# A change to a kernel

A Trainium2 kernel in raw Bass. Each change is traced through the code before it is run; then its result is given, and at the end why.

## The inputs

From the reference program:

~~~python
kernel_name = 'mk_rec_standalone_d1_rec_r8_ecd686'
_drawn_inputs = setup_inputs
def setup_inputs(seed: int=0):
    np.random.seed(seed)
    _w = jnp.asarray
    def _rec_inputs():
        import jax
        import jax.numpy as jnp
        _rk = jax.random.key(seed)
        r_x = jax.random.randint(jax.random.fold_in(_rk, 1), (2500,), 0, 2500, jnp.int32)
        return r_x
    r_x = _rec_inputs()
    def _L0_rec_setup():
        import jax, jax.numpy as jnp
        import numpy as np
        N_NODES = 2500
        N_EDGES = 40000
        D_EMB = 1024
        N_HID = 1024
        N_CLASS = 40
        def _spmm(row, col, val, x):
            msg = val[:, None] * x[col]
            return jax.ops.segment_sum(msg, row, num_segments=N_NODES)
        def _ngcf_layer(row, col, val, x, W1, W2):
            support = _spmm(row, col, val, x)
            return support @ W1 + support * x @ W2
        key = jax.random.key(seed)
        ks = jax.random.split(key, 10)
        x = jnp.arange(N_NODES, dtype=jnp.int64)
        edge_row = jax.random.randint(ks[0], (N_EDGES,), 0, N_NODES, dtype=jnp.int32)
        edge_col = jax.random.randint(ks[1], (N_EDGES,), 0, N_NODES, dtype=jnp.int32)
        edge_val = jax.random.uniform(ks[2], (N_EDGES,), dtype=jnp.float32)
        emb = jax.random.normal(ks[3], (N_NODES, D_EMB), dtype=jnp.float32) * 0.02
        s1 = 1.0 / np.sqrt(D_EMB)
        s2 = 1.0 / np.sqrt(N_HID)
        W1a = jax.random.normal(ks[4], (D_EMB, N_HID), dtype=jnp.float32) * s1
        W2a = jax.random.normal(ks[5], (D_EMB, N_HID), dtype=jnp.float32) * s1
        W1h = jax.random.normal(ks[6], (D_EMB, N_HID), dtype=jnp.float32) * s1
        W2h = jax.random.normal(ks[7], (D_EMB, N_HID), dtype=jnp.float32) * s1
        W1o = jax.random.normal(ks[8], (N_HID, N_CLASS), dtype=jnp.float32) * s2
        W2o = jax.random.normal(ks[9], (N_HID, N_CLASS), dtype=jnp.float32) * s2
        return {'x': x, 'edge_row': edge_row, 'edge_col': edge_col, 'edge_val': edge_val, 'emb': emb, 'W1a': W1a, 'W2a': W2a, 'W1h': W1h, 'W2h': W2h, 'W1o': W1o, 'W2o': W2o}
    _L0_rec_all = _L0_rec_setup()
    _L0_rec_in = {k: v for k, v in _L0_rec_all.items() if k in ('edge_row', 'edge_col', 'edge_val', 'emb', 'W1a', 'W2a', 'W1h', 'W2h', 'W1o', 'W2o')}
    del _L0_rec_all
    return {'r_x': r_x, 'L0_rec_edge_row': _L0_rec_in['edge_row'], 'L0_rec_edge_col': _L0_rec_in['edge_col'], 'L0_rec_edge_val': _L0_rec_in['edge_val'], 'L0_rec_emb': _L0_rec_in['emb'], 'L0_rec_W1a': _L0_rec_in['W1a'], 'L0_rec_W2a': _L0_rec_in['W2a'], 'L0_rec_W1h': _L0_rec_in['W1h'], 'L0_rec_W2h': _L0_rec_in['W2h'], 'L0_rec_W1o': _L0_rec_in['W1o'], 'L0_rec_W2o': _L0_rec_in['W2o']}
def setup_inputs(seed=0):
    import zlib
    import numpy as np
    out = dict(_drawn_inputs(seed))
    spreads = {}
    factors = {'L0_rec_edge_val': 4.305,
     'L0_rec_emb': 3.361,
     'L0_rec_W1h': 3.345,
     'L0_rec_W2h': 8.0,
     'L0_rec_W2o': 8.0}
    for name, (base, spread) in spreads.items():
        noise = np.random.default_rng([zlib.crc32(name.encode()), seed]).standard_normal(out[name].shape)
        drawn = base * np.exp(spread * noise) if base else spread * noise
        out[name] = jnp.asarray(drawn.astype(out[name].dtype))
    for name, factor in factors.items():
        out[name] = (out[name] * factor).astype(out[name].dtype)
    return out
~~~

## The kernel

This version passes the check below. Lines that stand in the diff are not repeated here, as marked.

~~~python
from contextlib import ExitStack
import concourse.bass as bass
from concourse import mybir
DT = mybir.dt
F32, F32R, I32, BF16, F16 = DT.float32, DT.float32r, DT.int32, DT.bfloat16, DT.float16
ALU = mybir.AluOpType
ACT = mybir.ActivationFunctionType
AXIS = mybir.AxisListType
P = 128
N_NODES, N_EDGES, D, N_CLASS = 2500, 40000, 1024, 40
M = 125
BINS = N_NODES // M
EP = 125
EJ = N_EDGES // EP
# ... lines 15 to 23 stand in the diff
GROUP = 8
COL_MID = N_NODES // 2
UNITS = (KC, KC // 2)
TURN = ({0: [0, 1], 1: [2], 2: [3], 3: [4], 4: [5], 5: [6], 6: [7]}, {0: [0, 1], 3: [2], 4: [3]})
CONVERT = ({0: [0, 1], 2: [2], 3: [3], 4: [4], 5: [5], 6: [6], 7: [7]}, {2: [0], 3: [1], 6: [2], 7: [3]})
MULTIPLY = ({1: [0], 2: [1], 3: [2], 4: [3], 5: [4], 6: [5], 7: [6, 7]}, {4: [0], 5: [1], 7: [2, 3]})
STARTS, EXTRAS = 0, 32
MAX_PAIR = PAIRS - 1
def ngcf_kernel(nc, edge_row, edge_col, edge_val, emb, w1h, w2h, w1o, w2o, out):
    h2 = nc.dram_tensor("h2", (N_NODES, D), F32, kind="Internal").ap()
    sources = [emb, h2]
    source_blocks = [t.rearrange("(b p) d -> b p d", p=M) for t in sources]
    h2_blocks = source_blocks[1]
    with ExitStack() as ctx:
        def sb(name, shape, dt):
# ... lines 39 to 54 stand in the diff
            edge = bin_sb("edge", [P, 8, EJ], F32)
            edge_16 = bin_sb("edge_16", [P, N_FIELDS + 1, EJ], F16)
            hot_hi = bin_sb("hot_hi", [P, 2, GROUP, TILES], F16)
            hot_place = bin_sb("hot_place", [P, P, GROUP], F16)
            hot_lo = bin_sb("hot_lo", [P, 2, N_FIELDS, P, GROUP], F16)
            iota_place = bin_sb("iota_place", [P, P, GROUP], F16)
            iota_hi = bin_sb("iota_hi", [P, TILES], F16)
            lower = bin_sb("lower", [P, P], F32)
            ones = bin_sb("ones", [P, P], F32)
            bin_stat = bin_sb("bin_stat", [P, 6, BINS], F32)
            bin_int = bin_sb("bin_int", [P, BINS], I32)
        e_row_i, e_col_i = edge[0:EP, 0].bitcast(I32), edge[0:EP, 1].bitcast(I32)
        e_pos_i, e_tmp_i = e_row_i, e_col_i
        e_val, e_rowf, e_bin, e_ind, e_scan, e_tmp = (edge[0:EP, n] for n in range(2, 8))
# ... lines 69 to 89 stand in the diff
        edges_in, consts_ready, counts_ready, base_ready = (
# ... lines 91 to 104 stand in the diff
        turned, conv_hi_ready, conv_lo_ready = both("turned"), both("conv_hi_ready"), sem("conv_lo_ready")
        unit_done, out_ready = both("unit_done"), both("out_ready")
        h2_stored = sem("h2_stored")
        soft_step, exp_ready, ln_ready, result_ready, stored = (
            sem("soft_step"), sem("exp_ready"), sem("ln_ready"), sem("result_ready"), sem("stored"))
        def bin_bounds(eng, b):
            first = eng.value_load(table[0:1, bass.ds(STARTS + b, 1)], min_val=0, max_val=MAX_PAIR)
# ... lines 112 to 118 stand in the diff
            with eng.If(lo < hi):
                with eng.Fori(lo, hi) as i:
                    pair(i.with_bounds(min_val=1, max_val=MAX_PAIR))
        def unit_chunks(layer, u):
            size = KC // UNITS[layer]
            return range(u * size, (u + 1) * size)
        def turned_unit(layer, u):
            n = 2 * KC // UNITS[layer]
            return ps[:, T_BANK + u % 2, 0:n * P].rearrange("p (s m) -> p s m", s=n)[:, :, 0:M]
        block_ctx = ctx.enter_context(nc.Block())
        @block_ctx.sync
        def _(sp):
            sp.dma_start(e_row_i, edge_row.rearrange("(p j) -> p j", p=EP)).then_inc(edges_in, 16)
# ... lines 132 to 150 stand in the diff
            sp.wait_ge(stored, 16)
        @block_ctx.gpsimd
        def _(pool):
            nc.gpsimd.iota(iota_row[:], pattern=[[1, P]], base=0, channel_multiplier=0,
                           allow_small_or_imprecise_dtypes=True).then_inc(consts_ready, 1)
            nc.gpsimd.iota(iota_place[:], pattern=[[1, P], [0, GROUP]], base=0, channel_multiplier=0,
                           allow_small_or_imprecise_dtypes=True).then_inc(consts_ready, 1)
            nc.gpsimd.iota(iota_hi[:], pattern=[[1, TILES]], base=0, channel_multiplier=0,
                           allow_small_or_imprecise_dtypes=True).then_inc(consts_ready, 1)
            nc.gpsimd.memset(ones[:], 1.0).then_inc(consts_ready, 1)
            pool.wait_ge(consts_ready, 4)
            nc.gpsimd.affine_select(out=lower[:], in_=ones[:], compare_op=ALU.is_gt, fill=0.0, base=0,
                                    pattern=[[1, P]], channel_multiplier=-1).then_inc(consts_ready, 1)
            nc.gpsimd.affine_select(out=ident[:], in_=ones[:], compare_op=ALU.is_equal, fill=0.0, base=0,
# ... lines 165 to 171 stand in the diff
            for layer in LAYERS:
# ... lines 173 to 214 stand in the diff
                    q = w * UNITS[layer] + u
                    act.wait_ge(turned[layer], q + 1)
                    if not isinstance(q, int) or q >= 2:
                        act.wait_ge(unit_done[layer], q - 1)
                    nc.scalar.activation((conv_hi, conv_f32)[layer][:, u % 2, :, 0:M], turned_unit(layer, u),
                                         ACT.Copy).then_inc(conv_hi_ready[layer], 1)
                def finish(w):
                    act.wait_ge(unit_done[layer], (w + 1) * UNITS[layer])
                    if layer == 0:
                        if not isinstance(w, int) or w >= 1:
                            act.wait_ge(h2_stored, w * 16)
                        nc.scalar.activation(h_out, ps[0:M, OUT_BANK:OUT_BANK + 2, :].rearrange("p n d -> p (n d)"),
                                             ACT.Relu).then_inc(out_ready[layer], 1)
                    else:
                        nc.scalar.activation(logits[:, bass.ds(w, 1), :].rearrange("p o k -> p (o k)"),
                                             ps[0:M, OUT_BANK, 0:N_CLASS], ACT.Copy).then_inc(out_ready[layer], 1)
                def store(w):
                    if layer == 0:
                        act.wait_ge(out_ready[layer], w + 1)
# ... lines 234 to 240 stand in the diff
                        support, ps[0:M, SUM_BANK[1 - parity]:SUM_BANK[1 - parity] + 2, :].rearrange("p n d -> p (n d)"),
                        ACT.Copy).then_inc(support_ready[layer], 1)
                def step(b, parity, sums=True, multiplies=True):
                    w = b - 1
                    later = not isinstance(b, int) or b >= 2
                    if sums:
                        first, extra = bin_bounds(act, b)
                        pair(first)
                    end = first if sums else total_pairs(act)
                    for c in range(KC):
                        if sums:
                            portion(act, first, extra, c, pair)
                        if multiplies:
                            if c == 0:
                                leave(b, parity, end, later)
                            for u in CONVERT[layer].get(c, []):
                                convert(w, u)
                            if c == 0 and later:
                                finish(w - 1)
                            if c == 1 and later:
                                store(w - 1)
                    if multiplies and sums:
                        load_block(b)
                if layer == 1:
                    act.wait_ge(h2_stored, 16 * BINS)
                load_block(0)
                step(0, 0, multiplies=False)
                step(1, 1)
                with act.Fori(2, BINS, 2) as b:
                    b = b.with_bounds(min_val=2, max_val=BINS - 2)
                    step(b, 0)
                    step(b + 1, 1)
                step(BINS, 0, sums=False)
                finish(BINS - 1)
                store(BINS - 1)
            act.wait_ge(soft_step, 2)
            nc.scalar.activation(exps, logits, ACT.Exp).then_inc(exp_ready, 1)
            act.wait_ge(soft_step, 3)
            nc.scalar.activation(stat[0:M, 1, :], stat[0:M, 0, :], ACT.Ln).then_inc(ln_ready, 1)
        @block_ctx.vector
        def _(dve):
            steps = [0]
            def then(ins):
                steps[0] += 1
# ... lines 285 to 291 stand in the diff
                if k < 2:
                    then(nc.vector.tensor_tensor(e_val, e_val, fields_bf[:, k], ALU.subtract))
            nc.vector.tensor_scalar(e_colc, e_col_i, -float(COL_MID), None, ALU.add)
            then(nc.vector.tensor_copy(e_rowf, e_row_i))
            then(nc.vector.tensor_scalar(e_bin, e_rowf, float(M), None, ALU.is_ge))
            for b in range(2, BINS):
                then(nc.vector.scalar_tensor_tensor(out=e_bin, in0=e_rowf, scalar=float(M * b), in1=e_bin,
                                                    op0=ALU.is_ge, op1=ALU.add))
            then(nc.vector.scalar_tensor_tensor(out=e_rloc, in0=e_bin, scalar=-float(M), in1=e_rowf,
                                                op0=ALU.mult, op1=ALU.add))
            then(nc.vector.memset(e_rank, 0.0))
            count = bin_stat[0:EP, 0, :]
            dve.wait_ge(consts_ready, 6)
            ones_row = ones[0:EP, 0:1].broadcast_to([EP, EJ])
            for b in range(BINS):
                then(nc.vector.tensor_scalar(e_ind, e_bin, float(b), None, ALU.is_equal))
                then(nc.vector.tensor_tensor_scan(e_scan, ones_row, e_ind, 0.0, ALU.mult, ALU.add))
                nc.vector.tensor_copy(count[:, b:b + 1], e_scan[:, EJ - 1:EJ])
                then(nc.vector.tensor_tensor(e_tmp, e_ind, e_scan, ALU.mult))
                then(nc.vector.tensor_tensor(e_rank, e_rank, e_tmp, ALU.add))
            dve.sem_inc(counts_ready, 1)
            dve.wait_ge(base_ready, 1)
            base = ps[0:EP, BASE_BANK, 0:BINS]
            totals = ps[:, BASE_BANK, 64:64 + BINS]
            pairs, incl, first, last = (bin_stat[:, k, :] for k in range(1, 5))
            off = bin_stat[0:EP, 5, :]
            then(nc.vector.tensor_scalar(bin_int[:], totals, float(PAIR - 1), None, ALU.add))
            then(nc.vector.tensor_scalar(bin_int[:], bin_int[:], 8, None, ALU.logical_shift_right))
# ... lines 320 to 327 stand in the diff
            nc.vector.tensor_copy(table[:, STARTS + BINS:STARTS + BINS + 1], incl[:, BINS - 1:BINS])
            then(nc.vector.tensor_scalar(table[:, EXTRAS:EXTRAS + BINS], last, -1.0, None, ALU.add))
            then(nc.vector.scalar_tensor_tensor(out=off, in0=first[0:EP], scalar=float(PAIR), in1=base,
                                                op0=ALU.mult, op1=ALU.add))
            then(nc.vector.tensor_scalar(off, off, -1.0, None, ALU.add))
            for b in range(BINS):
                then(nc.vector.tensor_scalar(e_tmp, e_bin, float(b), off[:, b:b + 1], ALU.is_equal, ALU.mult))
                then(nc.vector.tensor_tensor(e_rank, e_rank, e_tmp, ALU.add))
            then(nc.vector.tensor_copy(e_pos_i, e_rank))
            then(nc.vector.tensor_scalar(e_tmp_i, e_pos_i, 7, None, ALU.logical_shift_right))
            then(nc.vector.tensor_copy(e_hi, e_tmp_i))
            then(nc.vector.tensor_scalar(e_tmp_i, e_pos_i, TILE - 1, None, ALU.bitwise_and))
            then(nc.vector.tensor_copy(e_lo, e_tmp_i))
            def hots(g, s, free):
                if free:
                    dve.wait_ge(hot_used, g - 1)
                if not isinstance(g, int) or g >= 1:
                    dve.wait_ge(hot_ready, g)
                columns = bass.ds(g * GROUP, GROUP)
                def by_place(values):
                    return values.unsqueeze(1).broadcast_to([EP, P, GROUP])
                nc.vector.tensor_tensor(hot_place[0:EP], iota_place[0:EP], by_place(e_lo[:, columns]),
                                        ALU.is_equal).then_inc(place_ready, 1)
                for u in range(GROUP):
                    nc.vector.tensor_scalar(hot_hi[0:EP, s, u, :], iota_hi[0:EP, :], e_hi[:, bass.ds(g * GROUP + u, 1)],
                                            None, ALU.is_equal)
                dve.wait_ge(place_ready, g + 1)
                for f in range(N_FIELDS):
                    to = hot_lo[0:EP, s, f]
                    last = nc.vector.tensor_tensor(
                        to.bitcast(BF16) if f < 3 else to, hot_place[0:EP],
                        by_place((fields_bf[:, f] if f < 3 else fields_f16[:, f - 3])[:, columns]), ALU.mult)
                last.then_inc(hot_ready, 1)
            for g in range(2):
                hots(g, g % 2, False)
            with dve.Fori(2, EJ // GROUP, 2) as g:
                g = g.with_bounds(min_val=2, max_val=EJ // GROUP - 2)
                for u in range(2):
                    hots(g + u, u, True)
            dve.wait_ge(hot_used, EJ // GROUP)
            slot_field = [ps[:, FIELD_BANK + f, 0:TILES] for f in range(N_FIELDS)]
            then(nc.vector.tensor_copy(slot_val[:], slot_field[0]))
# ... lines 370 to 389 stand in the diff
                    dve.wait_ge(conv_hi_ready[layer], w * UNITS[layer] + u + 1)
                    nc.vector.tensor_tensor(conv_lo[:, u % 2, :, 0:M], turned_unit(layer, u),
                                            conv_hi[:, u % 2, :, 0:M].bitcast(F32),
                                            ALU.subtract).then_inc(conv_lo_ready, 1)
                def step(b, parity, sums=True, multiplies=True):
                    if sums:
                        first, extra = bin_bounds(dve, b)
                        pair(first)
                    for c in range(KC):
                        if sums:
                            portion(dve, first, extra, c, pair)
                        if multiplies:
                            if c == 0:
                                dve.wait_ge(support_ready[layer], b)
                                dve.wait_ge(block_in[layer], b * 16)
                                nc.vector.tensor_tensor(block, support, block, ALU.mult
                                                        ).then_inc(product_ready[layer], 1)
                            if layer == 0:
                                for u in CONVERT[layer].get(c, []):
                                    convert(b - 1, u)
                if layer == 0:
                    dve.wait_ge(dve_step, steps[0])
                    dve.wait_ge(slots_ready, 1)
                step(0, 0, multiplies=False)
                step(1, 1)
                with dve.Fori(2, BINS, 2) as b:
                    b = b.with_bounds(min_val=2, max_val=BINS - 2)
                    step(b, 0)
                    step(b + 1, 1)
                step(BINS, 0, sums=False)
            dve.wait_ge(out_ready[1], BINS)
            maxima = stat[0:M, 0, :]
            nc.vector.tensor_reduce(maxima, logits, AXIS.X, ALU.max).then_inc(soft_step, 1)
            dve.wait_ge(soft_step, 1)
            nc.vector.tensor_tensor(logits, logits, maxima.unsqueeze(2).broadcast_to([M, BINS, N_CLASS]),
                                    ALU.subtract).then_inc(soft_step, 1)
            dve.wait_ge(exp_ready, 1)
            nc.vector.tensor_reduce(maxima, exps, AXIS.X, ALU.add).then_inc(soft_step, 1)
            dve.wait_ge(ln_ready, 1)
            nc.vector.tensor_tensor(logits, logits, stat[0:M, 1, :].unsqueeze(2).broadcast_to([M, BINS, N_CLASS]),
                                    ALU.subtract).then_inc(result_ready, 1)
        @block_ctx.tensor
        def _(pe):
            pe.wait_ge(consts_ready, 6)
            pe.wait_ge(counts_ready, 1)
            nc.tensor.matmul(ps[0:EP, BASE_BANK, 0:BINS], lower[0:EP, 0:EP], bin_stat[0:EP, 0, :], start=True, stop=True)
            nc.tensor.matmul(ps[:, BASE_BANK, 64:64 + BINS], ones[0:EP, :], bin_stat[0:EP, 0, :],
                             start=True, stop=True).then_inc(base_ready, 1)
            def scatter(g, s, first):
                pe.wait_ge(hot_ready, g + 1)
                for u in range(GROUP):
                    for f in range(N_FIELDS):
                        hot = hot_lo[0:EP, s, f, :, u]
                        last = nc.tensor.matmul(ps[:, FIELD_BANK + f, 0:TILES], hot.bitcast(BF16) if f < 3 else hot,
                                                hot_hi[0:EP, s, u, :], start=first and u == 0, stop=True,
                                                skip_group_check=True)
                last.then_inc(hot_used, 1)
            for g in range(2):
                scatter(g, g % 2, g == 0)
            with pe.Fori(2, EJ // GROUP, 2) as g:
                for u in range(2):
# ... lines 451 to 458 stand in the diff
                        for part in (msg_hi, msg_lo):
                            for n in range(2):
                                last = nc.tensor.matmul(
                                    ps[:, SUM_BANK[parity] + n, :], row_hot[:, s, :],
                                    part[:, bass.ds(slot + s, 1), n * HALF:(n + 1) * HALF].rearrange("p o d -> p (o d)"),
                                    start=start and s == 0 and part is msg_hi, stop=True, skip_group_check=True)
                        last.then_inc(slot_free[layer], 1)
                conv_ready = (conv_lo_ready, conv_hi_ready[1])[layer]
                def turn(w, u):
                    q = w * UNITS[layer] + u
                    if not isinstance(q, int) or q >= 2:
                        pe.wait_ge(conv_ready, q - 1)
                    for k, (c, rows) in enumerate((c, rows) for c in unit_chunks(layer, u) for rows in (support, block)):
                        last = nc.tensor.transpose(ps[:, T_BANK + u % 2, k * P:k * P + M],
                                                   rows[:, c * P:(c + 1) * P], ident[0:M, 0:M])
                    last.then_inc(turned[layer], 1)
                def multiply(w, u):
                    pe.wait_ge(conv_ready, w * UNITS[layer] + u + 1)
                    if u == 0 and (not isinstance(w, int) or w >= 1):
                        pe.wait_ge(out_ready[layer], w)
                    for k, (c, of) in enumerate((c, of) for c in unit_chunks(layer, u) for of in range(2)):
                        if layer == 0:
                            hi, lo = conv_hi[:, u % 2, k, 0:M], conv_lo[:, u % 2, k, 0:M]
                            for x, y in ((hi, w_hi), (hi, w_lo), (lo, w_hi)):
                                for n in range(2):
                                    last = nc.tensor.matmul(
                                        ps[0:M, OUT_BANK + n, :], x, y[:, of * KC + c, n * HALF:(n + 1) * HALF],
                                        start=c == 0 and of == 0 and x is hi and y is w_hi, stop=True, skip_group_check=True)
                        else:
                            last = nc.tensor.matmul(ps[0:M, OUT_BANK, 0:N_CLASS], conv_f32[:, u % 2, k, 0:M],
                                                    w_out[:, of, c, :], start=c == 0 and of == 0, stop=True,
                                                    skip_group_check=True)
                    last.then_inc(unit_done[layer], 1)
                def step(b, parity, sums=True, multiplies=True):
                    if sums:
                        first, extra = bin_bounds(pe, b)
                        if not isinstance(b, int) or b >= 2:
                            pe.wait_ge(support_ready[layer], b - 1)
                        pair(first, parity, True)
                    for c in range(KC):
                        if sums:
                            portion(pe, first, extra, c, lambda i: pair(i, parity, False))
                        if multiplies:
                            if c == 0:
                                pe.wait_ge(support_ready[layer], b)
                                pe.wait_ge(product_ready[layer], b)
                            for u in MULTIPLY[layer].get(c, []):
                                multiply(b - 1, u)
                            for u in TURN[layer].get(c, []):
                                turn(b - 1, u)
                if layer == 0:
                    pe.wait_ge(w_lo_ready, 2 * KC)
                else:
                    pe.wait_ge(w_out_in, 32)
                step(0, 0, multiplies=False)
                step(1, 1)
                with pe.Fori(2, BINS, 2) as b:
                    b = b.with_bounds(min_val=2, max_val=BINS - 2)
                    step(b, 0)
                    step(b + 1, 1)
                step(BINS, 0, sums=False)
_INS = ["L0_rec_edge_row", "L0_rec_edge_col", "L0_rec_edge_val", "L0_rec_emb",
        "L0_rec_W1h", "L0_rec_W2h", "L0_rec_W1o", "L0_rec_W2o"]
def kernel(**inputs):
    import numpy as np
    import concourse.bacc as bacc
    from concourse.bass_utils import run_bass_kernel_spmd
    nc = bacc.Bacc("TRN2", target_bir_lowering=False, num_devices=1)
    arrays, args = {}, []
    for name in _INS:
        a = np.ascontiguousarray(inputs[name])
        arrays[f"in_{name}"] = a
        args.append(nc.dram_tensor(f"in_{name}", a.shape, mybir.dt.from_np(a.dtype), kind="ExternalInput").ap())
    out = nc.dram_tensor("out", (N_NODES, N_CLASS), F32, kind="ExternalOutput").ap()
    ngcf_kernel(nc, *args, out)
    return run_bass_kernel_spmd(nc, [arrays], core_ids=[0]).results[0]["out"]
~~~

## The check

Each version is built for the chip and then run in the instruction-level simulator with its race detector on. The run must end, and the outputs must be finite and agree with the reference within bounds. A version can fail by a data race, a semaphore race, a deadlock, NaN or inf, wrong values, a read of memory that it has not written, or a refusal by the build. The simulator fills memory that was never written with NaN and refuses most reads of bytes that still belong to an earlier tile.

## Change 1, to the kernel above

~~~diff
--- before.py
+++ after.py
@@ -15,9 +15,11 @@
 TILE = 128
 PAIR = 2 * TILE
 PAIRS = (N_EDGES + BINS * (PAIR - 1)) // PAIR
-PAIRS += PAIRS % 2
+RAW = (4, 8)
+MSG = (4, 8)
+ROUND = max(RAW) // 2
+PAIRS = -(-PAIRS // ROUND) * ROUND
 TILES = 2 * PAIRS
-RING = 4
 KC = D // P
 HALF = 512
 N_FIELDS = 5
@@ -39,16 +41,26 @@
             return ctx.enter_context(nc.sbuf_tensor(name, shape, dt))
         def sem(name):
             return ctx.enter_context(nc.semaphore(name))
-        w_hi = sb("w_hi", [P, 2 * KC, D], F32R)
-        w_lo = sb("w_lo", [P, 2 * KC, D], F32R)
-        raw = sb("raw", [P, RING, D], F32)
         slot_val = sb("slot_val", [P, TILES], F32)
         slot_row = sb("slot_row", [P, TILES], F32)
-        slot_col = sb("slot_col", [P, TILES], I32)
-        gather_idx = sb("gather_idx", [P, RING], I32)
+        slot_col = sb("slot_col", [P, TILES + max(RAW)], I32)
+        gather_idx = sb("gather_idx", [P, max(RAW)], I32)
         iota_row = sb("iota_row", [P, P], F32)
+        row_hot = sb("row_hot", [P, 2, P], F32R)
         ident = sb("ident", [P, P], F32)
         table = sb("table", [P, 64], I32)
+        stat = sb("stat", [P, 2, BINS], F32)
+        def layer_sb(memory, layer):
+            def named(name, shape, dt):
+                return memory.enter_context(nc.sbuf_tensor(f"{name}{layer}", shape, dt))
+            return (named("msg_hi", [P, MSG[layer], D], F32R),
+                    named("msg_lo", [P, MSG[layer], D], F32R),
+                    named("support", [P, D], F32),
+                    named("block", [P, D], F32))
+        hidden = ExitStack()
+        w_hi = hidden.enter_context(nc.sbuf_tensor("w_hi", [P, 2 * KC, D], F32R))
+        w_lo = hidden.enter_context(nc.sbuf_tensor("w_lo", [P, 2 * KC, D], F32R))
+        raw_hidden = hidden.enter_context(nc.sbuf_tensor("raw0", [P, RAW[0], D], F32))
         with ExitStack() as binning:
             def bin_sb(name, shape, dt):
                 return binning.enter_context(nc.sbuf_tensor(name, shape, dt))
@@ -69,21 +81,19 @@
         e_rank, e_hi = e_rowf, e_ind
         fields_bf, fields_f16 = edge_16[0:EP, 0:3].bitcast(BF16), edge_16[0:EP, 3:5]
         e_rloc, e_colc, e_lo = (edge_16[0:EP, n] for n in range(3, 6))
-        msg_hi = sb("msg_hi", [P, RING, D], F32R)
-        msg_lo = sb("msg_lo", [P, RING, D], F32R)
-        row_hot = sb("row_hot", [P, 2, P], F32R)
-        conv_hi = sb("conv_hi", [P, 2, 2, P], F32R)
-        conv_lo = sb("conv_lo", [P, 2, 2, P], F32R)
-        support_sb = sb("support", [P, D], F32)
-        block_sb = sb("own_rows", [P, D], F32)
-        h_sb = sb("h_sb", [P, D], F32)
+        with hidden:
+            memory_0 = layer_sb(hidden, 0)
+            h_sb = hidden.enter_context(nc.sbuf_tensor("h_sb", [P, D], F32))
+            conv_hi = hidden.enter_context(nc.sbuf_tensor("conv_hi", [P, 2, 2, P], F32R))
+            conv_lo = hidden.enter_context(nc.sbuf_tensor("conv_lo", [P, 2, 2, P], F32R))
+        memory_1 = layer_sb(ctx, 1)
+        raws = (raw_hidden, sb("raw1", [P, RAW[1], D], F32))
+        conv_f32 = sb("conv_f32", [P, 2, 4, P], F32)
         w_out = sb("w_out", [P, 2, KC, N_CLASS], F32)
         logits_sb = sb("logits", [P, BINS, N_CLASS], F32)
-        stat = sb("stat", [P, 2, BINS], F32)
-        support, block, h_out = support_sb[0:M], block_sb[0:M], h_sb[0:M]
-        conv_f32 = h_sb[:, :].rearrange("p (r s m) -> p r s m", r=2, s=4)
-        logits = logits_sb[0:M]
-        exps = support_sb[0:M, 0:BINS * N_CLASS].rearrange("p (b k) -> p b k", b=BINS)
+        exps_sb = sb("exps", [P, BINS, N_CLASS], F32)
+        msgs_hi, msgs_lo, supports, blocks = zip(memory_0, memory_1)
+        h_out, logits, exps = h_sb[0:M], logits_sb[0:M], exps_sb[0:M]
         ps = ctx.enter_context(nc.psum_tensor("ps", [P, 8, HALF], F32))
         BASE_BANK, FIELD_BANK = 0, 1
         SUM_BANK, OUT_BANK, T_BANK = (0, 2), 4, 6
@@ -91,14 +101,15 @@
             sem("edges_in"), sem("consts_ready"), sem("counts_ready"), sem("base_ready"))
         place_ready, hot_ready, hot_used, slots_ready = (
             sem("place_ready"), sem("hot_ready"), sem("hot_used"), sem("slots_ready"))
-        w_in = [sem(f"w_in{s}") for s in range(RING)]
+        w_in = [sem(f"w_in{s}") for s in range(RAW[0])]
         w_hi_ready, w_lo_ready, w_out_in = sem("w_hi_ready"), sem("w_lo_ready"), sem("w_out_in")
         dve_step = sem("dve_step")
         LAYERS = (0, 1)
         def both(name):
             return [sem(f"{name}{layer}") for layer in LAYERS]
-        row_in = [[sem(f"row_in{layer}_{s}") for s in range(RING)] for layer in LAYERS]
-        idx_copied, pairs_asked, gathered = both("idx_copied"), both("pairs_asked"), both("gathered")
+        row_in = [[sem(f"row_in{layer}_{s}") for s in range(RAW[layer])] for layer in LAYERS]
+        idx_copied, gathered = both("idx_copied"), both("gathered")
+        gathers_begun, gathers_asked = both("gathers_begun"), both("gathers_asked")
         msg_hi_ready, msg_lo_ready, row_hot_ready = both("msg_hi_ready"), both("msg_lo_ready"), both("row_hot_ready")
         slot_free = both("slot_free")
         block_in, support_ready, product_ready = both("block_in"), both("support_ready"), both("product_ready")
@@ -112,7 +123,7 @@
             extra = eng.value_load(table[0:1, bass.ds(EXTRAS + b, 1)], min_val=0, max_val=MAX_PAIR)
             return first, extra
         def total_pairs(eng):
-            return eng.value_load(table[0:1, STARTS + BINS:STARTS + BINS + 1], min_val=2, max_val=PAIRS)
+            return eng.value_load(table[0:1, STARTS + BINS:STARTS + BINS + 1], min_val=2 * ROUND, max_val=PAIRS)
         def portion(eng, first, extra, c, pair):
             lo = eng.snap(first + 1 + ((extra * c + KC - 1) >> 3))
             hi = eng.snap(first + 1 + ((extra * (c + 1) + KC - 1) >> 3))
@@ -132,19 +143,21 @@
             sp.dma_start(e_col_i, edge_col.rearrange("(p j) -> p j", p=EP)).then_inc(edges_in, 16)
             sp.dma_start(e_val, edge_val.rearrange("(p j) -> p j", p=EP)).then_inc(edges_in, 16)
             for q in range(2 * KC):
-                if q >= RING:
-                    sp.wait_ge(w_lo_ready, q - RING + 1)
+                if q >= RAW[0]:
+                    sp.wait_ge(w_lo_ready, q - RAW[0] + 1)
                 w = (w1h, w2h)[q // KC]
                 c = q % KC
-                sp.dma_start(raw[:, q % RING, :], w[c * P:(c + 1) * P, :]).then_inc(w_in[q % RING], 16)
+                sp.dma_start(raw_hidden[:, q % RAW[0], :], w[c * P:(c + 1) * P, :]).then_inc(w_in[q % RAW[0]], 16)
             sp.wait_ge(slots_ready, 1)
-            sp.dma_start(w_out[:, 0], w1o.rearrange("(c p) k -> p c k", p=P)).then_inc(w_out_in, 16)
-            sp.dma_start(w_out[:, 1], w2o.rearrange("(c p) k -> p c k", p=P)).then_inc(w_out_in, 16)
             total = total_pairs(sp)
             for layer in LAYERS:
-                with sp.Fori(0, total, 2) as i:
-                    for s in range(RING):
-                        sp.wait_ge(row_in[layer][s], i * 8 + 16)
+                if layer == 1:
+                    sp.wait_ge(h2_stored, 16 * BINS)
+                    for k, w in enumerate((w1o, w2o)):
+                        sp.dma_start(w_out[:, k], w.rearrange("(c p) k -> p c k", p=P)).then_inc(w_out_in, 16)
+                with sp.Fori(0, total, RAW[layer] // 2) as i:
+                    for s in range(RAW[layer]):
+                        sp.wait_ge(row_in[layer][s], i * (32 // RAW[layer]) + 16)
                         sp.sem_inc(gathered[layer], 1)
             sp.wait_ge(result_ready, 1)
             sp.dma_start(out.rearrange("(b p) k -> p b k", p=M), logits).then_inc(stored, 16)
@@ -165,7 +178,7 @@
                                     pattern=[[1, P]], channel_multiplier=-1).then_inc(consts_ready, 1)
             for q in range(2 * KC):
                 pool.wait_ge(w_hi_ready, q + 1)
-                nc.gpsimd.tensor_tensor(w_lo[:, q, :], raw[:, q % RING, :], w_hi[:, q, :].bitcast(F32),
+                nc.gpsimd.tensor_tensor(w_lo[:, q, :], raw_hidden[:, q % RAW[0], :], w_hi[:, q, :].bitcast(F32),
                                         ALU.subtract).then_inc(w_lo_ready, 1)
             pool.wait_ge(slots_ready, 1)
             total = total_pairs(pool)
@@ -173,42 +186,51 @@
                 if layer == 1:
                     pool.wait_ge(h2_stored, 16 * BINS)
                 source = sources[layer]
-                def gather_pair(i, h, free):
-                    if free:
-                        pool.wait_ge(msg_lo_ready[layer], i * 2 - 2)
+                ahead = RAW[layer] // 2
+                def copy_idx(i, h):
                     nc.gpsimd.tensor_copy(gather_idx[:, 2 * h:2 * h + 2],
                                           slot_col[:, bass.ds(i * 2, 2)]).then_inc(idx_copied[layer], 1)
+                def gather_pair(i, h):
                     pool.wait_ge(idx_copied[layer], i + 1)
-                    pool.sem_inc(pairs_asked[layer], 1)
-                    for s in (2 * h, 2 * h + 1):
+                    for s in range(2):
+                        if not isinstance(i, int):
+                            pool.wait_ge(msg_lo_ready[layer], i * 2 + s + 1 - RAW[layer])
+                        pool.sem_inc(gathers_begun[layer], 1)
                         nc.gpsimd.indirect_dma_start(
-                            out=raw[:, s, :], out_offset=None, in_=source,
-                            in_offset=bass.IndirectOffsetOnAxis(ap=gather_idx[:, s:s + 1], axis=0),
-                        ).then_inc(row_in[layer][s], 16)
-                for h in range(2):
-                    gather_pair(h, h, False)
-                with pool.Fori(2, total, 2) as i:
-                    i = i.with_bounds(min_val=2, max_val=PAIRS - 2)
-                    for h in range(2):
-                        gather_pair(i + h, h, True)
+                            out=raws[layer][:, 2 * h + s, :], out_offset=None, in_=source,
+                            in_offset=bass.IndirectOffsetOnAxis(ap=gather_idx[:, 2 * h + s:2 * h + s + 1], axis=0),
+                            engine_sem=gathers_asked[layer],
+                        ).then_inc(row_in[layer][2 * h + s], 16)
+                    pool.wait_ge(gathers_asked[layer], i * 2 + 2)
+                    copy_idx(i + ahead, h)
+                for h in range(ahead):
+                    copy_idx(h, h)
+                for h in range(ahead):
+                    gather_pair(h, h)
+                with pool.Fori(ahead, total, ahead) as i:
+                    i = i.with_bounds(min_val=ahead, max_val=PAIRS - ahead)
+                    for h in range(ahead):
+                        gather_pair(i + h, h)
         @block_ctx.scalar
         def _(act):
             nc.scalar.preload_act_table_set("natural_log_exp_and_others")
             for q in range(2 * KC):
-                act.wait_ge(w_in[q % RING], 16 * (q // RING + 1))
-                nc.scalar.activation(w_hi[:, q, :], raw[:, q % RING, :], ACT.Copy).then_inc(w_hi_ready, 1)
+                act.wait_ge(w_in[q % RAW[0]], 16 * (q // RAW[0] + 1))
+                nc.scalar.activation(w_hi[:, q, :], raw_hidden[:, q % RAW[0], :], ACT.Copy).then_inc(w_hi_ready, 1)
             act.wait_ge(slots_ready, 1)
             for layer in LAYERS:
+                raw, msg_hi, support, block = raws[layer], msgs_hi[layer], supports[layer][0:M], blocks[layer][0:M]
                 def load_block(w):
                     act.dma_start(block, source_blocks[layer][bass.ds(w, 1)].rearrange("o p d -> (o p) d")
                                   ).then_inc(block_in[layer], 16)
                 def pair(i):
-                    slot = act.snap((i & 1) * 2)
+                    slot = act.snap((i & (MSG[layer] // 2 - 1)) * 2)
+                    raw_slot = act.snap((i & (RAW[layer] // 2 - 1)) * 2)
                     for s in range(2):
                         act.wait_ge(gathered[layer], i * 2 + s + 1)
                         act.wait_ge(slot_free[layer], i * 2 + s + 1)
                         nc.scalar.activation(msg_hi[:, bass.ds(slot + s, 1), :].rearrange("p o d -> p (o d)"),
-                                             raw[:, bass.ds(slot + s, 1), :].rearrange("p o d -> p (o d)"),
+                                             raw[:, bass.ds(raw_slot + s, 1), :].rearrange("p o d -> p (o d)"),
                                              ACT.Copy, scale=slot_val[:, bass.ds(i * 2 + s, 1)],
                                              ).then_inc(msg_hi_ready[layer], 1)
                 def convert(w, u):
@@ -234,7 +256,7 @@
                         act.dma_start(h2_blocks[bass.ds(w, 1)].rearrange("o p d -> (o p) d"), h_out
                                       ).then_inc(h2_stored, 16)
                 def leave(b, parity, end, later):
-                    act.wait_ge(slot_free[layer], end * 2 + RING)
+                    act.wait_ge(slot_free[layer], end * 2 + MSG[layer])
                     if later:
                         act.wait_ge(turned[layer], (b - 1) * UNITS[layer])
                     nc.scalar.activation(
@@ -285,7 +307,7 @@
                 ins.then_inc(dve_step, 1)
                 dve.wait_ge(dve_step, steps[0])
             for layer in LAYERS:
-                dve.sem_inc(slot_free[layer], RING)
+                dve.sem_inc(slot_free[layer], MSG[layer])
             dve.wait_ge(edges_in, 48)
             for k in range(3):
                 then(nc.vector.tensor_copy(fields_bf[:, k], e_val))
@@ -320,8 +342,8 @@
             then(nc.vector.tensor_scalar(pairs, bin_int[:], 1.0, None, ALU.max))
             then(nc.vector.tensor_tensor_scan(incl, ones[:, 0:1].broadcast_to([P, BINS]), pairs, 0.0, ALU.mult, ALU.add))
             then(nc.vector.tensor_tensor(first, incl, pairs, ALU.subtract))
-            then(nc.vector.tensor_scalar(bin_int[:, 0:1], incl[:, BINS - 1:BINS], 1.0, None, ALU.add))
-            then(nc.vector.tensor_scalar(bin_int[:, 0:1], bin_int[:, 0:1], 1, 1, ALU.logical_shift_right, ALU.logical_shift_left))
+            then(nc.vector.tensor_scalar(bin_int[:, 0:1], incl[:, BINS - 1:BINS], float(ROUND - 1), None, ALU.add))
+            then(nc.vector.tensor_scalar(bin_int[:, 0:1], bin_int[:, 0:1], -ROUND, None, ALU.bitwise_and))
             then(nc.vector.tensor_copy(incl[:, BINS - 1:BINS], bin_int[:, 0:1]))
             then(nc.vector.tensor_tensor(last, incl, first, ALU.subtract))
             nc.vector.tensor_copy(table[:, STARTS:STARTS + BINS], first)
@@ -370,20 +392,24 @@
             then(nc.vector.tensor_tensor(slot_val[:], slot_val[:], slot_field[1], ALU.add))
             then(nc.vector.tensor_tensor(slot_val[:], slot_val[:], slot_field[2], ALU.add))
             then(nc.vector.tensor_copy(slot_row[:], slot_field[3]))
-            nc.vector.tensor_scalar(slot_col[:], slot_field[4], float(COL_MID), None, ALU.add).then_inc(slots_ready, 1)
+            nc.vector.memset(slot_col[:, TILES:], 0)
+            nc.vector.tensor_scalar(slot_col[:, 0:TILES], slot_field[4], float(COL_MID), None, ALU.add).then_inc(slots_ready, 1)
             for layer in LAYERS:
+                raw, msg_hi, msg_lo = raws[layer], msgs_hi[layer], msgs_lo[layer]
+                support, block = supports[layer][0:M], blocks[layer][0:M]
                 def pair(i):
-                    slot = dve.snap((i & 1) * 2)
+                    slot = dve.snap((i & (MSG[layer] // 2 - 1)) * 2)
+                    raw_slot = dve.snap((i & (RAW[layer] // 2 - 1)) * 2)
                     for s in range(2):
                         dve.wait_ge(msg_hi_ready[layer], i * 2 + s + 1)
                         nc.vector.scalar_tensor_tensor(
                             out=msg_lo[:, bass.ds(slot + s, 1), :].rearrange("p o d -> p (o d)"),
-                            in0=raw[:, bass.ds(slot + s, 1), :].rearrange("p o d -> p (o d)"),
+                            in0=raw[:, bass.ds(raw_slot + s, 1), :].rearrange("p o d -> p (o d)"),
                             scalar=slot_val[:, bass.ds(i * 2 + s, 1)],
                             in1=msg_hi[:, bass.ds(slot + s, 1), :].rearrange("p o d -> p (o d)").bitcast(F32),
                             op0=ALU.mult, op1=ALU.subtract).then_inc(msg_lo_ready[layer], 1)
                     for s in range(2):
-                        dve.wait_ge(slot_free[layer], i * 2 + s + 3)
+                        dve.wait_ge(slot_free[layer], i * 2 + s + MSG[layer] - 1)
                         nc.vector.tensor_scalar(row_hot[:, s, :], iota_row[:], slot_row[:, bass.ds(i * 2 + s, 1)],
                                                 None, ALU.is_equal).then_inc(row_hot_ready[layer], 1)
                 def convert(w, u):
@@ -451,8 +477,10 @@
                     scatter(g + u, u, False)
             pe.wait_ge(slots_ready, 1)
             for layer in LAYERS:
+                msg_hi, msg_lo = msgs_hi[layer], msgs_lo[layer]
+                support, block = supports[layer][0:M], blocks[layer][0:M]
                 def pair(i, parity, start):
-                    slot = pe.snap((i & 1) * 2)
+                    slot = pe.snap((i & (MSG[layer] // 2 - 1)) * 2)
                     for s in range(2):
                         pe.wait_ge(msg_lo_ready[layer], i * 2 + s + 1)
                         pe.wait_ge(row_hot_ready[layer], i * 2 + s + 1)
~~~

### Trace

1. Hunks in order.
- Constants: `RING` gives way to `RAW = (4, 8)`, `MSG = (4, 8)`, `ROUND = 4`.
- Allocation: `slot_col` grows by 8, `gather_idx` to 8, and `row_hot` and `stat` move to the persistent part. Stack `hidden` holds `w_hi`, `w_lo`, `raw0`, the layer 0 buffers, `h_sb` and the conv buffers. The layer 1 buffers are allocated after `hidden` closes.
- Semaphores: `row_in` is sized per layer; `gathers_begun` and `gathers_asked` replace `pairs_asked`.
- SP: `w_out` loads move behind `h2_stored`, and the gather loop step changes.
- Pool: index copies run ahead, gathers wait per tile and carry `engine_sem`.
- ACT, DVE, PE: slot masks, the `slot_free` base, rounding of the total, a memset of the `slot_col` tail, and per-layer buffer bindings.

2. Sizes per partition. (40000 + 20·255)//256 = 176, already a multiple of 4, so PAIRS = 176 and TILES = 352. The persistent part is 1408 + 1408 + 1440 + 32 + 512 + 1024 + 512 + 256 + 160 = 6752 B. Weights plus `raw0` add 65536·2 + 16384 = 147456. Binning adds 10240 + 3840 + 11264 + 2048 + 20480 + 2048 + 704 + 512 + 512 + 480 + 80 = 52208. The peak is 206416 B against about 208 KiB (212992). The layer 0 set after binning is 49152, giving 203360. Layer 1 is 119552 + 6752 = 126304. All fit.

3. Which bytes alias? `w_hi` covers 6752..72288 and `w_lo` 72288..137824. Layer 1 covers 6752..126304: `msg_hi1` and `msg_lo1` fill the `w_hi` range, and the rest through `exps` lies in `w_lo`. The buffers `raw0`, `h_sb` and `conv_hi` are untouched by layer 1. The question is therefore whether every layer 1 first write follows the last PE read of the weights.

4. That last read is in `multiply(19, 7)`, which ends in `last.then_inc(unit_done[layer], 1)`. ACT's `finish(19)` waits `unit_done` ≥ 160 and increments `out_ready[0]` to 20. `store(19)` waits for that and its DMA brings `h2_stored` to 320. PE matmuls complete in program order, so the chain covers all weight reads.
- Pool: `pool.wait_ge(h2_stored, 16 * BINS)` precedes the `raw1` gathers.
- SP: the same wait precedes the `w_out` DMAs.
- ACT: the same wait precedes `load_block(0)`, `msg_hi1`, `support1`, `conv_f32` and logits.
- DVE: `msg_lo1` waits for `msg_hi_ready[1]`, which only ACT raises later; the product waits for `support_ready[1]`.
- PE waits `w_out_in` ≥ 32, the full count of both loads.
No layer 1 writer escapes the chain.

5. Does layer 0 data meet binning data? `memory_0` overlays the binning buffers. ACT and Pool start only after `slots_ready`, raised after `hot_used` reached 40. `row_hot` no longer overlays anything.

6. Raw ring, layer 0 (ahead 2). Pair 2, s=0 waits `msg_lo_ready` ≥ 4+0+1-4 = 1, so tile 0 is finished with raw slot 0. s=1 waits for 2. In layer 1 (ahead 4), pair 4, s=0 waits 8+1-8 = 1 for slot 0. Pair 7, s=1 waits 8, slot 7, last used by tile 7. Readers use `(i & 3) * 2`: pair 6 gives slot 4, which matches h=2. The initial pairs have integer `i` and need no wait.

7. SP counts. Layer 0: i=2 waits 2·8+16 = 32. Layer 1: i=4 waits 4·4+16 = 32, the second gather on each of eight semaphores. The next gather on one semaphore comes only after `msg_lo_ready`, which depends on `gathered`, so no two gathers share a count in flight. The total must be a multiple of 4; step 10 checks it.

8. Message ring. `slot_free[1]` starts at 8. Tile 8 waits for 9, i.e. tile 0 consumed. `row_hot` has two slots, and tile t must follow consumption of t-2, a value MSG+t-1. The line `i * 2 + s + MSG[layer] - 1` is that value: 7 at t=0, 9 at t=2. `leave` waits `end * 2 + MSG[layer]`, all tiles before the next bin.

9. Index copies. Pool issues copies 0 and 1, then gather 0, which waits `idx_copied` ≥ 1, issues two DMAs, waits `gathers_asked` ≥ 2 and copies pair 2 over `gather_idx[:, 0:2]`. Gather 2 waits for 3, which copy 2 supplies. Is the overwrite safe while the data is in flight? By the Trainium skill's DMA page, software descriptors are computed on the Q7 cores before the SDMA engines move bytes, so a signal of finished generation would release the indices. The code takes `engine_sem` as that signal, one per gather; the Trainium skill does not say how that argument counts. At the end of layer 1, pair 175 copies 179, columns 358..359 of 360, in bounds. The tail is written by `nc.vector.memset(slot_col[:, TILES:], 0)` just before the instruction that increments `slots_ready` on the same FIFO engine. At the layer switch the copies of pairs `total` and `total + 1` are not waited for by index count, and layer 1's first copies rewrite those bytes. Both are Pool instructions on identical partitions, so each core writes its own in order; copy `total` also precedes the last gather's wait. Only a detector that distrusts same-core order could object.

10. Rounding. `incl + 3` goes to int32, then `bitwise_and` with -4. For 163: 166 & -4 = 164. In raw-bit mode an immediate is a 32-bit pattern, so 0xFFFFFFFC is meaningful, and the operand is int32. The maximum is 176. Extra pairs fall in the last bin through `last`, with zero values and column 1250, a valid row. The bound `min_val=8` holds, as at least 20 pairs exist.

11. Names. `raw`, `msg_hi`, `support` and `block` are bound per layer before their closures run in the same iteration; the weight loops use `raw_hidden`. `conv_f32` is written and read over `0:M` with four segments. `exps` is written by ACT before DVE reads it. No printed line keeps `RING`.

12. Weighing. No certain fault appears. The riskiest new access is the rewrite of `gather_idx` while gathers are outstanding, closed by `pool.wait_ge(gathers_asked[layer], i * 2 + 2)`. The aliasing of weights is closed by the `h2_stored` waits. Residual doubt rests on how `engine_sem` is counted, the unwaited copy at the layer switch and the negative immediate. The forecast is a pass, with a data race on `gather_idx` as the likeliest alternative.

Verdict before the run: it passes the check (chance of passing: 75 in 100).

### Result

The version failed with a data race.

~~~text
RaceCondition: Single-core race (core 0)
WRITE(gather_idx) without proper synchronization with prior op READ(gather_idx) that updates row_in0_0 to 16, but this WRITE only waited on row_in0_0 >= 0.
Prior Instruction I-202 :  PL DMACopy out=[dt.float32@raw0_set:[[4096, 128], [1, 1024]]] in=[dt.float32@in_L0_rec_emb_set:[[1024, 2500], [1, 1024]], dt.int32@gather_idx_set:[[8, 128], [1, 1]], R[Pool_last_index_200]] queue=qPoolDynamic mode=Copy oob_is_err=True cce_op=AluOpType.bypass single_packet=False ant_dge_precooked=False  update:S[row_in0_0]+=16 update:S[gathers_asked0]++1
Current Instruction I-208 :  PL TensorCopy wait:S[gathers_asked0]>=2 out=[dt.int32@gather_idx_set:[[8, 128], [1, 2]]] in=[dt.int32@slot_col_set+4:[[360, 128], [1, 2]]]  update:S[idx_copied0]++1
~~~

## Trying a fix

The message sets a write, I-208, against a read, I-202. I-202 is tile 0's gather; it reads column 0 of `gather_idx` and adds 16 to `row_in0_0`. I-208 is `copy_idx(i + ahead, h)` at i=0: pair 2 is copied over columns 0 and 1 after `gathers_asked0` >= 2 alone, with `row_in0_0` >= 0 known. The check ends the index read at the gather's completion, so the added wait on `gathers_asked` does not release the column. A repair needs proof of arrival. Waiting for pair i itself would stall Pool between pairs. Copying pair i+1 instead overwrites pair i+1-ahead, proved by `gathered` >= 2i+4-RAW, which the next gather's `msg_lo_ready` waits imply anyway. The unwaited copy at the layer switch is closed too.

~~~diff
--- before.py
+++ after.py
@@ -110,5 +110,5 @@
         row_in = [[sem(f"row_in{layer}_{s}") for s in range(RAW[layer])] for layer in LAYERS]
         idx_copied, gathered = both("idx_copied"), both("gathered")
-        gathers_begun, gathers_asked = both("gathers_begun"), both("gathers_asked")
+        gathers_begun = both("gathers_begun")
         msg_hi_ready, msg_lo_ready, row_hot_ready = both("msg_hi_ready"), both("msg_lo_ready"), both("row_hot_ready")
         slot_free = both("slot_free")
@@ -186,4 +186,5 @@
                 if layer == 1:
                     pool.wait_ge(h2_stored, 16 * BINS)
+                    pool.wait_ge(idx_copied[0], total + 1)
                 source = sources[layer]
                 ahead = RAW[layer] // 2
@@ -200,8 +201,8 @@
                             out=raws[layer][:, 2 * h + s, :], out_offset=None, in_=source,
                             in_offset=bass.IndirectOffsetOnAxis(ap=gather_idx[:, 2 * h + s:2 * h + s + 1], axis=0),
-                            engine_sem=gathers_asked[layer],
                         ).then_inc(row_in[layer][2 * h + s], 16)
-                    pool.wait_ge(gathers_asked[layer], i * 2 + 2)
-                    copy_idx(i + ahead, h)
+                    if not isinstance(i, int) or i == ahead - 1:
+                        pool.wait_ge(gathered[layer], i * 2 + 4 - RAW[layer])
+                        copy_idx(i + 1, (h + 1) % ahead)
                 for h in range(ahead):
                     copy_idx(h, h)
~~~

Pair 2's copy now follows `gathered` >= 2, hence both gathers of pair 0; in layer 1 pair 4's copy does the same. Copies number `total + 1` in layer 0, matching the new wait, and the last one reads at most columns 352 and 353 of 360. `gathered` rises only from SP, in order, so no wait circles. The remaining risk is a second fault in later layer 1 code that the early stop hid. Chance of passing: 82 in 100.

The patched version passed the check.

The run bears out the order by arrival: no race or deadlock was reported in either layer. It does not show the `total + 1` wait to be needed, and the patched version was not run on a chip. The patch is a cure. Copies now run one pair ahead instead of two or four. "`msg_lo_ready` waits imply anyway" holds only for a pair's second gather; the first waits for one tile less.

## Why change 1 failed

The checker ties an indirect DMA's read of its index operand to the DMA's own completion semaphore at its full increment; the `engine_sem` count does not end that read for it. The rule comes from the message.

Before the change, `pool.wait_ge(msg_lo_ready[layer], i * 2 - 2)` stood in front of the copy, and that count rests on `gathered` and so on both row semaphores.

These runs do not settle harm on a chip.

The trace in hindsight. Step 9 asked the right question, whether the overwrite is safe in flight, and let `pool.wait_ge(gathers_asked[layer], i * 2 + 2)` close it on an unproven assumption: that `engine_sem` marks the end of the index read. The Trainium skill's DMA page names the ordering that an author has, the completion semaphore at its full increment. Here that is `row_in`, and nothing before the copy of pair 2 waited on it. A comparison with the removed `msg_lo_ready` wait would have shown that the index buffer had lost its completion wait. Step 6 checked the new per-tile wait for the raw slots only. Step 12 named the rewrite of `gather_idx` as the riskiest access and the likeliest fault, which was right, but called it closed by the same wait.

Step 9's second doubt, the uncounted last copies at the layer switch, was not reported by a run. The patched version makes one copy beyond the total and counts it with `pool.wait_ge(idx_copied[0], total + 1)`. The ring counts of steps 6 and 8 hold.

To carry over. When a change moves the rewrite of an indirect DMA's index buffer ahead of its old wait, check that the new wait implies the DMA's full completion count; this checker did not accept the `engine_sem` count as the end of the index read.
